# Gated cross-attention, then a quantised feed-forward block with residuals

A Trainium2 kernel in raw Bass, and a series of changes to it. Each change is traced through the code, then its result is given.

The batch is cut into groups of `GT` = 4 sequences, and every compute engine runs `step(n, front, mid, tail)`: attention and the first quantisation for group n, the hidden layer for group n - 1, the output projection for group n - 2. Steps 0 and 1 and the last two are unrolled, and a `Fori` loop runs those between. Most SBUF tiles, such as `x1`, `h_g`, `h_y` and `sum_y`, have one buffer of four slots, one per sequence, reused by each group, and PSUM holds the scores, transposes and matmul results. The SP queue loads the groups and stores `res`, Pool computes scales and residuals, ScalarE the activations, TensorE matmuls and transposes, and VectorE statistics and quantisation. Only semaphores order the engines, and, outside the set-up work, each wait names a cumulative count computed from the group index.

## The inputs

The reference program's inputs, by name, type and shape:

~~~text
x: float32 [16, 128, 256]
ctx_2048: float32 [16, 128, 256]
mask_BxS2_bk0: bool [16, 128]
g_xattn: float32 [1]
g_ffn: float32 [1]
L0_ffn_w1: float32 [1024, 256]
L0_ffn_b1: float32 [1024]
L0_ffn_ln_g: float32 [1024]
L0_ffn_ln_b: float32 [1024]
L0_ffn_w2: float32 [256, 1024]
L0_ffn_b2: float32 [256]
~~~

## The kernel

This version passes the check below.

~~~python
from contextlib import ExitStack
import concourse.bass as bass
from concourse import mybir
F32 = mybir.dt.float32
F16 = mybir.dt.float16
BF16 = mybir.dt.bfloat16
U8 = mybir.dt.uint8
ALU = mybir.AluOpType
ACT = mybir.ActivationFunctionType
AX = mybir.AxisListType
P = 128
GT = 4
PARTS = 3
ZB = 3
KB = 16
MAGIC = 1536.0
ROUND32 = 1.5 * 2.0 ** 23
EPS = 1e-5
CLIP = 1e-5
QMAX = 127.0
MASKED = 1e30
LOWEST = -1e28
def gated_xattn_ffn(nc, x, ctx, mask, g_x, g_f, w1, b1, ln_g, ln_b, w2, b2, out):
    B, S, D = x.shape
    F = w1.shape[0]
    assert S == P and ctx.shape[1] == P and B % GT == 0 and D == 2 * P and F % P == 0
    NG = B // GT
    DC = D // P
    FC = F // P
    HALF = F // 2
    SCALE = float(D) ** -0.5
    x_g = x.rearrange("(n t) s d -> n s t d", t=GT)
    ctx_g = ctx.rearrange("(n t) m d -> n m t d", t=GT)
    out_g = out.rearrange("(n h t) s d -> n h s t d", h=2, t=GT // 2)
    with ExitStack() as stack:
        def sb(name, shape, dt=F32):
            return stack.enter_context(nc.sbuf_tensor(name, shape, dt))
        def bank(name, shape, dt=F32):
            return stack.enter_context(nc.psum_tensor(name, shape, dt))
        def sem(name):
            return stack.enter_context(nc.semaphore(name))
        ident = sb("ident", [P, P])
        ident16 = sb("ident16", [P, P], F16)
        identb = sb("identb", [P, P], BF16)
        ones = sb("ones", [P, P])
        ones_row = sb("ones_row", [1, P], BF16)
        zero_g = sb("zero_g", [P, GT])
        eps_g = sb("eps_g", [P, GT])
        power_g = sb("power_g", [P, GT])
        scale_g = sb("scale_g", [P, GT])
        nscale_g = sb("nscale_g", [P, GT])
        over_f = sb("over_f", [P, GT])
        mask_u8 = sb("mask_u8", [1, B * P], U8)
        mask_row = sb("mask_row", [1, B * P], BF16)
        gates = sb("gates", [P, 2])
        tg = sb("tg", [P, 2])
        w1_in = sb("w1_in", [P, FC, D])
        w2_in = sb("w2_in", [P, DC, F])
        w1_q = sb("w1_q", [P, FC, D], BF16)
        w2_q = sb("w2_q", [P, DC, F], BF16)
        w1T = sb("w1T", [P, DC, F], BF16)
        w2T = sb("w2T", [P, FC, D], BF16)
        absum8 = sb("absum8", [P, 2, FC])
        absum = sb("absum", [P, 2])
        wmean = sb("wmean", [P, 2])
        winv = sb("winv", [P, 2])
        unit1 = sb("unit1", [P, 1])
        unit2 = sb("unit2", [P, 1])
        b1_in = sb("b1_in", [FC, P])
        b1_rest = sb("b1_rest", [FC, 2, P])
        b1_part = sb("b1_part", [FC, PARTS, P], BF16)
        round_c = sb("round_c", [P, 1])
        b1_rows = sb("b1_rows", [KB, F], BF16)
        lng = sb("lng", [P, F])
        lnb = sb("lnb", [P, F])
        b2_in = sb("b2_in", [P, D])
        b2g = sb("b2g", [P, D])
        x_in = sb("x_in", [P, GT, D])
        ctx_in = sb("ctx_in", [P, GT, D])
        x_st = sb("x_st", [P, GT, 6])
        x_mv = sb("x_mv", [P, GT, 2])
        x_c = sb("x_c", [P, GT, D])
        minus_g = sb("minus_g", [P, GT])
        x_nm = sb("x_nm", [P, GT])
        m_nm = sb("m_nm", [P, GT])
        ve = sb("ve", [P, GT])
        rstd = sb("rstd", [P, GT])
        rs = sb("rs", [P, GT])
        nrs = sb("nrs", [P, GT])
        xcT = sb("xcT", [P, GT, 4, P])
        smax = sb("smax", [P, GT])
        nbias = sb("nbias", [P, GT])
        probs = sb("probs", [P, GT, P])
        den = sb("den", [P, GT])
        den1 = sb("den1", [P, GT])
        rden = sb("rden", [P, GT])
        rgate = sb("rgate", [P, GT])
        probsT = sb("probsT", [P, GT, P])
        x1 = sb("x1", [P, GT, D])
        m_st = sb("m_st", [P, GT, 6])
        m_mv = sb("m_mv", [P, GT, 2])
        x1_c = sb("x1_c", [P, GT, D])
        amax1 = sb("amax1", [P, GT])
        ve1 = sb("ve1", [P, GT])
        rstd1 = sb("rstd1", [P, GT])
        rr1 = sb("rr1", [P, GT])
        ms1 = sb("ms1", [P, GT])
        ms1e = sb("ms1e", [P, GT])
        rrms1 = sb("rrms1", [P, GT])
        f1 = sb("f1", [P, GT])
        nm1 = sb("nm1", [P, GT])
        cl1 = sb("cl1", [P, GT])
        rc1 = sb("rc1", [P, GT])
        c1 = sb("c1", [P, GT])
        a1 = sb("a1", [P, GT])
        inv_a1 = sb("inv_a1", [P, GT])
        q1 = sb("q1", [P, GT, D], F16)
        qT = sb("qT", [P, GT, DC, P], BF16)
        r_part = sb("r_part", [P, GT, KB], BF16)
        r_rest1 = sb("r_rest1", [P, GT])
        r_rest2 = sb("r_rest2", [P, GT])
        rT = sb("rT", [KB, GT, P], BF16)
        h_s = sb("h_s", [P, GT, F])
        h_g = sb("h_g", [P, GT, F])
        h_y = sb("h_y", [P, GT, F])
        sum_h = sb("sum_h", [P, GT])
        nmu = sb("nmu", [P, GT])
        sum_v = sb("sum_v", [P, GT])
        ve_h = sb("ve_h", [P, GT])
        ve_h2 = sb("ve_h2", [P, GT])
        rstd_h = sb("rstd_h", [P, GT])
        sum_y = sb("sum_y", [P, GT])
        amax2 = sb("amax2", [P, GT])
        ms2 = sb("ms2", [P, GT])
        ms2e = sb("ms2e", [P, GT])
        rrms2 = sb("rrms2", [P, GT])
        nm2 = sb("nm2", [P, GT])
        cl2 = sb("cl2", [P, GT])
        rc2 = sb("rc2", [P, GT])
        c2 = sb("c2", [P, GT])
        a2 = sb("a2", [P, GT])
        q2 = sb("q2", [P, GT, F], F16)
        q2T = sb("q2T", [P, 2, FC, P], BF16)
        res = sb("res", [P, B, D])
        ps_z = bank("ps_z", [P, ZB, HALF])
        ps_q2 = bank("ps_q2", [P, FC, P], F16)
        ps_o = bank("ps_o", [P, 512])
        ps_f = bank("ps_f", [P, 3, 512])
        ps_s = ps_f[:, 2, :].rearrange("p (t m) -> p t m", t=GT)
        ps_pt = ps_f[:, 0, :].rearrange("p (t s) -> p t s", t=GT)
        ps_v = ps_f[:, 1:3, :].rearrange("p b (t d) -> p (b t) d", t=2)
        ps_q = ps_f[:, 0, :].bitcast(F16).rearrange("p (t c s) -> p t c s", t=GT, c=DC)
        ps_r = ps_f[:, 1, 0:GT * P // 2].bitcast(BF16).rearrange("p (t s) -> p t s", t=GT)
        ps_w = ps_z[:, 0:2, :].rearrange("p b f -> p (b f)").bitcast(BF16)
        ps_w2 = (ps_z[:, 2, :].bitcast(BF16), ps_q2[:, :, :].rearrange("p k s -> p (k s)").bitcast(BF16))
        ps_m = ps_o[:, 0:2]
        ld_small, ld_mask, ld_b1, ld_gates, ld_rows = (sem(s) for s in
            ("ld_small", "ld_mask", "ld_b1", "ld_gates", "ld_rows"))
        ld_w1, ld_w2, ld_x, ld_ctx = sem("ld_w1"), sem("ld_w2"), sem("ld_x"), sem("ld_ctx")
        s_const, s_ident = sem("s_const"), sem("s_ident")
        s_maskrow, s_b1 = sem("s_maskrow"), sem("s_b1")
        s_b1rows = sem("s_b1rows")
        s_wa, s_wsum, s_wmean, s_wr, s_wq = (sem(s) for s in ("s_wa", "s_wsum", "s_wmean", "s_wr", "s_wq"))
        s_wt, s_wT = sem("s_wt"), sem("s_wT")
        s_tanh, s_b2g = sem("s_tanh"), sem("s_b2g")
        gate_xs, gate_ms, gate_xc, gate_x1c = sem("gate_xs"), sem("gate_ms"), sem("gate_xc"), sem("gate_x1c")
        s_nmx, s_nm1 = sem("s_nmx"), sem("s_nm1")
        s_wabs2, s_wround, s_wunit, s_b1part = sem("s_wabs2"), sem("s_wround"), sem("s_wunit"), sem("s_b1part")
        s_xst, s_xmv, s_xc, s_ve, s_rstd, s_rs = (sem(s) for s in
            ("s_xst", "s_xmv", "s_xc", "s_ve", "s_rstd", "s_rs"))
        s_tp, s_xcT, s_sc, s_smax, s_nb, s_exp = (sem(s) for s in
            ("s_tp", "s_xcT", "s_sc", "s_smax", "s_nb", "s_exp"))
        s_pt, s_probsT, s_pv, s_den, s_x1 = (sem(s) for s in ("s_pt", "s_probsT", "s_pv", "s_den", "s_x1"))
        s_mst, s_mmv, s_x1c, s_amax1 = (sem(s) for s in ("s_mst", "s_mmv", "s_x1c", "s_amax1"))
        s_pool1, s_f1, s_k1, s_a1, s_inv = (sem(s) for s in ("s_pool1", "s_f1", "s_k1", "s_a1", "s_inv"))
        s_q1, s_q1t, s_qT, s_rp, s_rpart, s_rt, s_rT = (sem(s) for s in
            ("s_q1", "s_q1t", "s_qT", "s_rp", "s_rpart", "s_rt", "s_rT"))
        s_z, s_silu, s_res = sem("s_z"), sem("s_silu"), sem("s_res")
        s_gelu, s_nmu, s_sv, s_t, s_y, s_sy, s_amax2 = (sem(s) for s in
            ("s_gelu", "s_nmu", "s_sv", "s_t", "s_y", "s_sy", "s_amax2"))
        s_vh, s_rstdh, s_ms2, s_rrms2, s_k2, s_c2 = (sem(s) for s in
            ("s_vh", "s_rstdh", "s_ms2", "s_rrms2", "s_k2", "s_c2"))
        s_q2, s_q2t, s_q2T, s_o, s_out, st_out = (sem(s) for s in
            ("s_q2", "s_q2t", "s_q2T", "s_o", "s_out", "st_out"))
        block = stack.enter_context(nc.Block())
        def bcast(ap, n):
            return ap.unsqueeze(2).broadcast_to([P, GT, n])
        def schedule(eng, step):
            step(0, True, False, False)
            step(1, True, True, False)
            with eng.Fori(2, NG) as n:
                step(n, True, True, True)
            step(NG, False, True, True)
            step(NG + 1, False, False, True)
        def dyn(tile, at, size=1):
            return tile[:, at:at + size] if isinstance(at, int) else tile[:, bass.ds(at, size)]
        @block.sync
        def _(sp):
            def load(n):
                if not (isinstance(n, int) and n == 0):
                    sp.wait_ge(s_x1, n * GT)
                sp.dma_start(x_in[:, :, :], x_g[bass.ds(n, 1)].rearrange("o s t d -> (o s) t d")).then_inc(ld_x, 16)
                sp.dma_start(ctx_in[:, :, :], ctx_g[bass.ds(n, 1)].rearrange("o m t d -> (o m) t d")).then_inc(ld_ctx, 16)
            def store(n):
                for h in range(2):
                    sp.wait_ge(s_out, n * GT + 2 * h + 2)
                    sp.dma_start(out_g[bass.ds(n, 1), h].rearrange("o s t d -> (o s) t d"),
                                 dyn(res, n * GT + 2 * h, 2)).then_inc(st_out, 16)
            load(0)
            sp.dma_start(w1_in[:, :, :], w1.rearrange("(k p) d -> p k d", p=P)).then_inc(ld_w1, 16)
            sp.dma_start(w2_in[:, :, :], w2.rearrange("(k p) i -> p k i", p=P)).then_inc(ld_w2, 16)
            load(1)
            load(2)
            with sp.Fori(2, NG - 1) as n:
                store(n - 2)
                load(n + 1)
            for n in range(NG - 3, NG):
                store(n)
            sp.wait_ge(st_out, 16 * 2 * NG)
        @block.gpsimd
        def _(pool):
            pool.memset(ident[:, :], 0.0).then_inc(s_const, 1)
            pool.memset(ident16[:, :], 0.0).then_inc(s_const, 1)
            pool.memset(identb[:, :], 0.0).then_inc(s_const, 1)
            pool.wait_ge(s_const, 3)
            for m in (ident, ident16, identb):
                pool.affine_select(out=m[:, :], in_=m[:, :], compare_op=ALU.not_equal, fill=1.0, base=0,
                                   pattern=[[-1, P]], channel_multiplier=1).then_inc(s_ident, 1)
            pool.memset(ones[:, :], 1.0).then_inc(s_const, 1)
            pool.memset(ones_row[:, :], 1.0).then_inc(s_const, 1)
            for tile, value in ((zero_g, 0.0), (eps_g, EPS), (power_g, -0.5), (scale_g, SCALE),
                                (nscale_g, -SCALE), (over_f, 1.0 / F), (minus_g, -1.0)):
                pool.memset(tile[:, :], value).then_inc(s_const, 1)
            pool.memset(r_part[:, :, :], 0.0).then_inc(s_const, 1)
            pool.memset(b1_rows[:, :], 0.0).then_inc(s_const, 1)
            pool.wait_ge(s_const, 14)
            def masks():
                pool.wait_ge(ld_mask, 16)
                pool.tensor_scalar(mask_row[:, :], mask_u8[:, :], -1.0, MASKED, ALU.add, ALU.mult).then_inc(s_maskrow, 1)
            def bias_parts():
                pool.wait_ge(ld_b1, 16)
                pool.tensor_copy(b1_part[:, 0, :], b1_in[:, :]).then_inc(s_b1, 1)
                pool.wait_ge(s_b1, 1)
                pool.tensor_tensor(b1_rest[:, 0, :], b1_in[:, :], b1_part[:, 0, :], ALU.subtract).then_inc(s_b1, 1)
                pool.wait_ge(s_b1, 2)
                pool.tensor_copy(b1_part[:, 1, :], b1_rest[:, 0, :]).then_inc(s_b1, 1)
                pool.wait_ge(s_b1, 3)
                pool.tensor_tensor(b1_rest[:, 1, :], b1_rest[:, 0, :], b1_part[:, 1, :], ALU.subtract).then_inc(s_b1, 1)
                pool.wait_ge(s_b1, 4)
                pool.tensor_copy(b1_part[:, 2, :], b1_rest[:, 1, :]).then_inc(s_b1part, 1)
                pool.wait_ge(s_tanh, 1)
                pool.wait_ge(ld_small, 16 * 3)
                pool.tensor_scalar(b2g[:, :], b2_in[:, :], tg[:, 1:2], 0.0, ALU.mult, ALU.add).then_inc(s_b2g, 1)
            def centre_x(n):
                pool.wait_ge(s_xmv, n + 1)
                pool.tensor_tensor(x_nm[:, :], x_mv[:, :, 0], minus_g[:, :], ALU.mult).then_inc(s_nmx, 1)
                pool.wait_ge(s_nmx, n + 1).then_inc(gate_xc, 1)
                for t in range(GT):
                    pool.tensor_scalar(x_c[:, t, :], x_in[:, t, :], x_nm[:, t:t + 1], 1.0, ALU.add, ALU.mult)\
                        .then_inc(s_xc, 1)
            def powers_x(n):
                pool.wait_ge(s_xmv, n + 1)
                pool.tensor_tensor(ve[:, :], x_mv[:, :, 1], eps_g[:, :], ALU.add).then_inc(s_ve, 1)
                pool.wait_ge(s_ve, n + 1)
                pool.tensor_tensor(rstd[:, :], ve[:, :], power_g[:, :], ALU.pow).then_inc(s_rstd, 1)
                pool.wait_ge(s_rstd, n + 1)
                pool.tensor_tensor(rs[:, :], rstd[:, :], scale_g[:, :], ALU.mult)
                pool.tensor_tensor(nrs[:, :], rstd[:, :], nscale_g[:, :], ALU.mult).then_inc(s_rs, 1)
            def centre_x1(n):
                pool.wait_ge(s_mmv, n + 1)
                pool.tensor_tensor(m_nm[:, :], m_mv[:, :, 0], minus_g[:, :], ALU.mult).then_inc(s_nm1, 1)
                pool.wait_ge(s_nm1, n + 1).then_inc(gate_x1c, 1)
                for t in range(GT):
                    pool.tensor_scalar(x1_c[:, t, :], x1[:, t, :], m_nm[:, t:t + 1], 1.0, ALU.add, ALU.mult)\
                        .then_inc(s_x1c, 1)
            def powers_x1(n):
                steps = 6
                pool.wait_ge(s_mmv, n + 1)
                pool.tensor_tensor(ve1[:, :], m_mv[:, :, 1], eps_g[:, :], ALU.add).then_inc(s_pool1, 1)
                pool.wait_ge(s_pool1, n * steps + 1)
                pool.tensor_tensor(rstd1[:, :], ve1[:, :], power_g[:, :], ALU.pow).then_inc(s_pool1, 1)
                pool.wait_ge(s_pool1, n * steps + 2)
                pool.tensor_tensor(rr1[:, :], rstd1[:, :], rstd1[:, :], ALU.mult).then_inc(s_pool1, 1)
                pool.wait_ge(s_pool1, n * steps + 3)
                pool.tensor_tensor(ms1[:, :], rr1[:, :], m_mv[:, :, 1], ALU.mult).then_inc(s_pool1, 1)
                pool.wait_ge(s_pool1, n * steps + 4)
                pool.tensor_tensor(ms1e[:, :], ms1[:, :], eps_g[:, :], ALU.add).then_inc(s_pool1, 1)
                pool.wait_ge(s_pool1, n * steps + 5)
                pool.tensor_tensor(rrms1[:, :], ms1e[:, :], power_g[:, :], ALU.pow).then_inc(s_pool1, 1)
                pool.wait_ge(s_pool1, n * steps + 6)
                pool.tensor_tensor(f1[:, :], rrms1[:, :], rstd1[:, :], ALU.mult).then_inc(s_f1, 1)
            def inverse_parts(n):
                steps = 4
                pool.wait_ge(s_inv, n + 1)
                pool.tensor_tensor(r_part[:, :, 0:3], bcast(inv_a1[:, :], PARTS), bcast(zero_g[:, :], PARTS),
                                   ALU.add).then_inc(s_rp, 1)
                pool.wait_ge(s_rp, n * steps + 1)
                pool.tensor_tensor(r_rest1[:, :], inv_a1[:, :], r_part[:, :, 0], ALU.subtract).then_inc(s_rp, 1)
                pool.wait_ge(s_rp, n * steps + 2)
                pool.tensor_tensor(r_part[:, :, 3:6], bcast(r_rest1[:, :], PARTS), bcast(zero_g[:, :], PARTS),
                                   ALU.add).then_inc(s_rp, 1)
                pool.wait_ge(s_rp, n * steps + 3)
                pool.tensor_tensor(r_rest2[:, :], r_rest1[:, :], r_part[:, :, 3], ALU.subtract).then_inc(s_rp, 1)
                pool.wait_ge(s_rp, n * steps + 4)
                pool.tensor_tensor(r_part[:, :, 6:9], bcast(r_rest2[:, :], PARTS), bcast(zero_g[:, :], PARTS),
                                   ALU.add).then_inc(s_rpart, 1)
            def residual(n):
                for t in range(GT):
                    pool.tensor_tensor(dyn(res, n * GT + t), x1[:, t:t + 1, :], b2g[:, :].unsqueeze(1), ALU.add)\
                        .then_inc(s_res, 1)
            def powers_h(n):
                pool.wait_ge(s_sv, (n + 1) * GT)
                pool.tensor_tensor(ve_h[:, :], sum_v[:, :], over_f[:, :], ALU.mult).then_inc(s_vh, 1)
                pool.wait_ge(s_vh, n * 2 + 1)
                pool.tensor_tensor(ve_h2[:, :], ve_h[:, :], eps_g[:, :], ALU.add).then_inc(s_vh, 1)
                pool.wait_ge(s_vh, n * 2 + 2)
                pool.tensor_tensor(rstd_h[:, :], ve_h2[:, :], power_g[:, :], ALU.pow).then_inc(s_rstdh, 1)
            def powers_y(n):
                pool.wait_ge(s_sy, (n + 1) * GT)
                pool.tensor_tensor(ms2[:, :], sum_y[:, :], over_f[:, :], ALU.mult).then_inc(s_ms2, 1)
                pool.wait_ge(s_ms2, n * 2 + 1)
                pool.tensor_tensor(ms2e[:, :], ms2[:, :], eps_g[:, :], ALU.add).then_inc(s_ms2, 1)
                pool.wait_ge(s_ms2, n * 2 + 2)
                pool.tensor_tensor(rrms2[:, :], ms2e[:, :], power_g[:, :], ALU.pow).then_inc(s_rrms2, 1)
            def step(n, front, mid, tail):
                if front:
                    centre_x(n)
                if tail:
                    powers_y(n - 2)
                if front:
                    powers_x(n)
                if isinstance(n, int) and n == 0:
                    masks()
                    bias_parts()
                if front:
                    centre_x1(n)
                    powers_x1(n)
                    inverse_parts(n)
                if mid:
                    powers_h(n - 1)
                if front:
                    residual(n)
            schedule(pool, step)
        @block.scalar
        def _(act):
            act.dma_start(gates[:, 0:1], g_x.rearrange("(a n) -> a n", a=1).partition_broadcast(P)).then_inc(ld_gates, 16)
            act.dma_start(gates[:, 1:2], g_f.rearrange("(a n) -> a n", a=1).partition_broadcast(P)).then_inc(ld_gates, 16)
            act.dma_start(mask_u8[:, :], mask.rearrange("b m -> (b m)").rearrange("(a n) -> a n", a=1)).then_inc(ld_mask, 16)
            act.dma_start(b1_in[:, :], b1.rearrange("(k p) -> k p", p=P)).then_inc(ld_b1, 16)
            act.dma_start(b2_in[:, :], b2.rearrange("(a n) -> a n", a=1).partition_broadcast(P)).then_inc(ld_small, 16)
            act.dma_start(lng[:, :], ln_g.rearrange("(a n) -> a n", a=1).partition_broadcast(P)).then_inc(ld_small, 16)
            act.dma_start(lnb[:, :], ln_b.rearrange("(a n) -> a n", a=1).partition_broadcast(P)).then_inc(ld_small, 16)
            act.wait_ge(ld_gates, 32)
            act.activation(tg[:, :], gates[:, :], ACT.Tanh).then_inc(s_tanh, 1)
            def abs_w2():
                act.wait_ge(ld_w2, 16)
                for i in range(4):
                    act.activation(h_s[:, i // 2, (i % 2) * HALF:(i % 2 + 1) * HALF],
                                   w2_in[:, i // 2, (i % 2) * HALF:(i % 2 + 1) * HALF],
                                   ACT.Abs, accum_out=absum8[:, 1, i:i + 1]).then_inc(s_wabs2, 1)
            def round_weights():
                act.wait_ge(s_wunit, 1)
                for i, w_in in enumerate((w1_in, w2_in)):
                    flat = w_in[:, :, :].rearrange("p a b -> p (a b)")
                    act.activation(flat, flat, ACT.Identity, scale=winv[:, i:i + 1], bias=round_c[:, 0:1])\
                       .then_inc(s_wround, 1)
            def bias_rows():
                act.wait_ge(s_b1part, 1)
                for i in range(PARTS):
                    for j in range(PARTS):
                        act.dma_start(b1_rows[PARTS * i + j:PARTS * i + j + 1, :].rearrange("o (k p) -> o k p", p=P),
                                      b1_part[:, j, :]).then_inc(ld_rows, 16)
            def copy_xc(n, t):
                act.wait_ge(s_tp, n * GT + t + 1)
                act.activation(xcT[:, t, :, :].rearrange("p a b -> p (a b)"), ps_f[:, t % 2, :], ACT.Copy)\
                   .then_inc(s_xcT, 1)
            def softmax(n):
                act.wait_ge(s_nb, n + 1)
                for t in range(GT):
                    act.activation(probs[:, t, :], ps_s[:, t, :], ACT.Exp, bias=nbias[:, t:t + 1],
                                   scale=rs[:, t:t + 1], accum_out=den[:, t:t + 1]).then_inc(s_exp, 1)
            def copy_probs(n):
                act.wait_ge(s_pt, n + 1)
                act.activation(probsT[:, :, :], ps_pt, ACT.Copy).then_inc(s_probsT, 1)
            def silu(n, t):
                for h in range(2):
                    i = 2 * t + h
                    act.wait_ge(s_z, n * GT * 2 + i + 1)
                    act.activation(h_s[:, t, h * HALF:(h + 1) * HALF], ps_z[:, i % ZB, :], ACT.Silu,
                                   scale=a1[:, t:t + 1]).then_inc(s_silu, 1)
            def gelu(n, t):
                act.wait_ge(s_silu, (n * GT + t + 1) * 2)
                act.activation(h_g[:, t, :], h_s[:, t, :], ACT.Gelu, accum_out=sum_h[:, t:t + 1]).then_inc(s_gelu, 1)
            def variance(n, t):
                act.wait_ge(s_nmu, n + 1)
                act.activation(h_s[:, t, :], h_g[:, t, :], ACT.Square, bias=nmu[:, t:t + 1],
                               accum_out=sum_v[:, t:t + 1]).then_inc(s_sv, 1)
            def square(n, t):
                act.wait_ge(s_y, n * GT + t + 1)
                act.activation(h_g[:, t, :], h_y[:, t, :], ACT.Square, accum_out=sum_y[:, t:t + 1]).then_inc(s_sy, 1)
            def step(n, front, mid, tail):
                if mid:
                    silu(n - 1, 0)
                    silu(n - 1, 1)
                if front:
                    copy_xc(n, 0)
                if mid:
                    silu(n - 1, 2)
                if front:
                    copy_xc(n, 1)
                if mid:
                    silu(n - 1, 3)
                if front:
                    copy_xc(n, 2)
                    copy_xc(n, 3)
                if isinstance(n, int) and n == 0:
                    abs_w2()
                if front:
                    softmax(n)
                    copy_probs(n)
                if isinstance(n, int) and n == 0:
                    round_weights()
                    bias_rows()
                if mid:
                    for t in range(GT):
                        gelu(n - 1, t)
                    for t in range(GT):
                        variance(n - 1, t)
                    for t in range(GT):
                        square(n - 1, t)
            schedule(act, step)
        @block.tensor
        def _(pe):
            def weight_sums():
                pe.wait_ge(s_wsum, 1)
                pe.matmul(ps_m, ones[:, :], absum[:, :], start=True, stop=True).then_inc(s_wmean, 1)
            def turn_weights():
                pe.wait_ge(s_wq, 1)
                for k in range(FC):
                    for c in range(DC):
                        last = pe.transpose(ps_w[:, c * F + k * P:c * F + (k + 1) * P], w1_q[:, k, c * P:(c + 1) * P],
                                            identb[:, :])
                last.then_inc(s_wt, 1)
                pe.wait_ge(s_wq, 2)
                for k in range(FC):
                    for c in range(DC):
                        at = (k * DC + c) * P
                        last = pe.transpose(ps_w2[at // F][:, at % F:at % F + P], w2_q[:, c, k * P:(k + 1) * P],
                                            identb[:, :])
                last.then_inc(s_wt, 1)
            def turn(n, t):
                if t == 0:
                    pe.wait_ge(ld_ctx, 16 * (n + 1))
                    if not (isinstance(n, int) and n == 0):
                        pe.wait_ge(s_qT, n)
                        pe.wait_ge(s_rT, n)
                pe.wait_ge(s_xc, n * GT + t + 1)
                if t >= 2:
                    pe.wait_ge(s_xcT, n * GT + t - 1)
                for c in range(DC):
                    pe.transpose(ps_f[:, t % 2, c * P:(c + 1) * P], x_c[:, t, c * P:(c + 1) * P], ident[:, :])
                for c in range(DC):
                    last = pe.transpose(ps_f[:, t % 2, (2 + c) * P:(3 + c) * P], ctx_in[:, t, c * P:(c + 1) * P],
                                        ident[:, :])
                last.then_inc(s_tp, 1)
            def scores(n, t):
                pe.wait_ge(s_xcT, n * GT + t + 1)
                pe.matmul(ps_s[:, t, :], xcT[:, t, 0, :], xcT[:, t, 2, :], start=True, stop=False)
                pe.matmul(ps_s[:, t, :], xcT[:, t, 1, :], xcT[:, t, 3, :], start=False, stop=False)
                pe.matmul(ps_s[:, t, :], ones_row[:, :], dyn(mask_row, (n * GT + t) * P, P), start=False, stop=True)\
                  .then_inc(s_sc, 1)
            def turn_probs(n):
                for t in range(GT):
                    pe.wait_ge(s_exp, n * GT + t + 1)
                    last = pe.transpose(ps_pt[:, t, :], probs[:, t, :], ident[:, :])
                last.then_inc(s_pt, 1)
            def read_out(n):
                pe.wait_ge(s_probsT, n + 1)
                for t in range(GT):
                    pe.matmul(ps_v[:, t, :], probsT[:, t, :], ctx_in[:, t, :], start=True, stop=True).then_inc(s_pv, 1)
            def quantised(n):
                for t in range(GT):
                    pe.wait_ge(s_q1, n * GT + t + 1)
                    for c in range(DC):
                        last = pe.transpose(ps_q[:, t, c, :], q1[:, t, c * P:(c + 1) * P], ident16[:, :])
                last.then_inc(s_q1t, 1)
                pe.wait_ge(s_rpart, n + 1)
                for t in range(GT):
                    last = pe.transpose(ps_r[0:KB, t, :], r_part[:, t, :], identb[:, :])
                last.then_inc(s_rt, 1)
            def hidden(n, t):
                if t == 0:
                    pe.wait_ge(s_qT, n + 1)
                    pe.wait_ge(s_rT, n + 1)
                for h in range(2):
                    i = 2 * t + h
                    if i >= ZB:
                        pe.wait_ge(s_silu, n * GT * 2 + i - ZB + 1)
                    elif not (isinstance(n, int) and n == 0):
                        pe.wait_ge(s_silu, n * GT * 2)
                    z = ps_z[:, i % ZB, :]
                    for c in range(DC):
                        pe.matmul(z, qT[:, t, c, :], w1T[:, c, h * HALF:(h + 1) * HALF], start=(c == 0), stop=False)
                    pe.matmul(z, rT[:, t, :], b1_rows[:, h * HALF:(h + 1) * HALF], start=False, stop=True)\
                      .then_inc(s_z, 1)
            def turn_q2(n, t):
                pe.wait_ge(s_q2, n * GT + t + 1)
                if t:
                    pe.wait_ge(s_q2T, n * GT + t)
                for k in range(FC):
                    last = pe.transpose(ps_q2[:, k, :], q2[:, t, k * P:(k + 1) * P], ident16[:, :])
                last.then_inc(s_q2t, 1)
            def result(n, t):
                pe.wait_ge(s_q2T, n * GT + t + 1)
                if t:
                    pe.wait_ge(s_out, n * GT + t)
                for k in range(FC):
                    last = pe.matmul(ps_o[:, 0:D], q2T[:, t % 2, k, :], w2T[:, k, :], start=(k == 0), stop=(k == FC - 1))
                last.then_inc(s_o, 1)
            def step(n, front, mid, tail):
                first = isinstance(n, int) and n == 0
                for t in range(GT):
                    if mid:
                        hidden(n - 1, t)
                    if front:
                        turn(n, t)
                        if first and t == 0:
                            pe.wait_ge(s_maskrow, 1)
                        if t:
                            scores(n, t - 1)
                    if tail:
                        turn_q2(n - 2, t)
                        result(n - 2, t)
                if front:
                    scores(n, GT - 1)
                if first:
                    weight_sums()
                if front:
                    turn_probs(n)
                    read_out(n)
                if first:
                    turn_weights()
                if front:
                    quantised(n)
                if first:
                    pe.wait_ge(ld_rows, 16 * PARTS * PARTS)
                    pe.wait_ge(s_wT, 3)
            pe.wait_ge(s_const, 14)
            pe.wait_ge(s_ident, 3)
            schedule(pe, step)
        @block.vector
        def _(dve):
            def x_stats(n):
                dve.wait_ge(ld_x, 16 * (n + 1))
                for t in range(GT):
                    last = dve.bn_stats(x_st[:, t, :], x_in[:, t, :])
                last.then_inc(s_xst, 1)
                dve.wait_ge(s_xst, n + 1).then_inc(gate_xs, 1)
                for t in range(GT):
                    last = dve.bn_aggr(x_mv[:, t, :], x_st[:, t, :])
                last.then_inc(s_xmv, 1)
            def row_max(n):
                dve.wait_ge(s_sc, (n + 1) * GT)
                dve.tensor_reduce(smax[:, :], ps_s, AX.X, ALU.max).then_inc(s_smax, 1)
                dve.wait_ge(s_rs, n + 1)
                dve.wait_ge(s_smax, n + 1)
                dve.scalar_tensor_tensor(out=nbias[:, :], in0=smax[:, :], scalar=LOWEST, in1=nrs[:, :],
                                         op0=ALU.max, op1=ALU.mult).then_inc(s_nb, 1)
            def gate(n):
                dve.wait_ge(s_exp, (n + 1) * GT)
                dve.tensor_scalar(den1[:, :], den[:, :], 0.5, None, ALU.max).then_inc(s_den, 1)
                dve.wait_ge(s_den, n * 3 + 1)
                dve.reciprocal(rden[:, :], den1[:, :]).then_inc(s_den, 1)
                dve.wait_ge(s_den, n * 3 + 2)
                dve.tensor_scalar(rgate[:, :], rden[:, :], tg[:, 0:1], None, ALU.mult).then_inc(s_den, 1)
            def attended(n):
                dve.wait_ge(s_den, n * 3 + 3)
                if not (isinstance(n, int) and n == 0):
                    dve.wait_ge(s_res, n * GT)
                for t in range(GT):
                    dve.wait_ge(s_pv, n * GT + 2 * (t // 2) + 2)
                    dve.scalar_tensor_tensor(out=x1[:, t, :], in0=ps_v[:, t, :], scalar=rgate[:, t:t + 1],
                                             in1=x_in[:, t, :], op0=ALU.mult, op1=ALU.add).then_inc(s_x1, 1)
                dve.wait_ge(s_x1, (n + 1) * GT)
                for t in range(GT):
                    last = dve.bn_stats(m_st[:, t, :], x1[:, t, :])
                last.then_inc(s_mst, 1)
                dve.wait_ge(s_mst, n + 1).then_inc(gate_ms, 1)
                for t in range(GT):
                    last = dve.bn_aggr(m_mv[:, t, :], m_st[:, t, :])
                last.then_inc(s_mmv, 1)
            def row_max1(n):
                dve.wait_ge(s_x1c, (n + 1) * GT)
                dve.tensor_reduce(amax1[:, :], x1_c[:, :, :], AX.X, ALU.max, apply_absolute_value=True).then_inc(s_amax1, 1)
            def scales1(n):
                dve.wait_ge(s_f1, n + 1)
                dve.wait_ge(s_amax1, n + 1)
                dve.tensor_tensor(nm1[:, :], amax1[:, :], f1[:, :], ALU.mult).then_inc(s_k1, 1)
                dve.wait_ge(s_k1, n * 3 + 1)
                dve.tensor_scalar(cl1[:, :], nm1[:, :], CLIP, None, ALU.max).then_inc(s_k1, 1)
                dve.wait_ge(s_k1, n * 3 + 2)
                dve.reciprocal(rc1[:, :], cl1[:, :]).then_inc(s_k1, 1)
                if not (isinstance(n, int) and n == 0):
                    dve.wait_ge(s_silu, n * GT * 2)
                else:
                    dve.wait_ge(s_wunit, 1)
                dve.tensor_scalar(a1[:, :], cl1[:, :], unit1[:, 0:1], None, ALU.mult).then_inc(s_a1, 1)
                dve.wait_ge(s_k1, n * 3 + 3)
                dve.scalar_tensor_tensor(out=c1[:, :], in0=rc1[:, :], scalar=QMAX, in1=f1[:, :],
                                         op0=ALU.mult, op1=ALU.mult).then_inc(s_a1, 1)
                dve.wait_ge(s_a1, n * 2 + 1)
                dve.reciprocal(inv_a1[:, :], a1[:, :]).then_inc(s_inv, 1)
            def quantise1(n):
                dve.wait_ge(s_a1, n * 2 + 2)
                for t in range(GT):
                    dve.tensor_scalar(q1[:, t, :], x1_c[:, t, :], c1[:, t:t + 1], MAGIC, ALU.mult, ALU.add).then_inc(s_q1, 1)
            def copy1(n):
                dve.wait_ge(s_q1t, n + 1)
                dve.tensor_scalar(qT[:, :, :, :].rearrange("p t c s -> p (t c s)"),
                                  ps_q.rearrange("p t c s -> p (t c s)"), MAGIC, None, ALU.subtract)\
                   .then_inc(s_qT, 1)
                dve.wait_ge(s_rt, n + 1)
                dve.tensor_copy(rT[:, :, :], ps_r[0:KB, :, :]).then_inc(s_rT, 1)
            def mean(n):
                dve.wait_ge(s_gelu, (n + 1) * GT)
                dve.tensor_scalar(nmu[:, :], sum_h[:, :], -1.0 / F, None, ALU.mult).then_inc(s_nmu, 1)
            def norm(n, t):
                dve.wait_ge(s_nmu, n + 1)
                dve.scalar_tensor_tensor(out=h_y[:, t, :], in0=h_g[:, t, :], scalar=nmu[:, t:t + 1], in1=lng[:, :],
                                         op0=ALU.add, op1=ALU.mult).then_inc(s_t, 1)
            def norm2(n, t):
                dve.wait_ge(s_rstdh, n + 1)
                dve.wait_ge(s_t, n * GT + t + 1)
                dve.scalar_tensor_tensor(out=h_y[:, t, :], in0=h_y[:, t, :], scalar=rstd_h[:, t:t + 1], in1=lnb[:, :],
                                         op0=ALU.mult, op1=ALU.add).then_inc(s_y, 1)
            def row_max2(n, t):
                dve.wait_ge(s_y, n * GT + t + 1)
                dve.tensor_reduce(amax2[:, t:t + 1], h_y[:, t, :], AX.X, ALU.max, apply_absolute_value=True)\
                   .then_inc(s_amax2, 1)
            def scales2(n):
                dve.wait_ge(s_rrms2, n + 1)
                dve.wait_ge(s_amax2, (n + 1) * GT)
                dve.tensor_tensor(nm2[:, :], amax2[:, :], rrms2[:, :], ALU.mult).then_inc(s_k2, 1)
                dve.wait_ge(s_k2, n * 3 + 1)
                dve.tensor_scalar(cl2[:, :], nm2[:, :], CLIP, None, ALU.max).then_inc(s_k2, 1)
                dve.wait_ge(s_k2, n * 3 + 2)
                dve.reciprocal(rc2[:, :], cl2[:, :]).then_inc(s_k2, 1)
                dve.tensor_scalar(a2[:, :], cl2[:, :], unit2[:, 0:1], None, ALU.mult).then_inc(s_c2, 1)
                dve.wait_ge(s_k2, n * 3 + 3)
                dve.scalar_tensor_tensor(out=c2[:, :], in0=rc2[:, :], scalar=QMAX, in1=rrms2[:, :],
                                         op0=ALU.mult, op1=ALU.mult).then_inc(s_c2, 1)
            def quantise2(n, t):
                dve.wait_ge(s_c2, n * 2 + 2)
                dve.tensor_scalar(q2[:, t, :], h_y[:, t, :], c2[:, t:t + 1], MAGIC, ALU.mult, ALU.add).then_inc(s_q2, 1)
            def copy2(n, t):
                dve.wait_ge(s_q2t, n * GT + t + 1)
                if t >= 2:
                    dve.wait_ge(s_o, n * GT + t - 1)
                dve.tensor_scalar(q2T[:, t % 2, :, :].rearrange("p k s -> p (k s)"),
                                  ps_q2[:, :, :].rearrange("p k s -> p (k s)"), MAGIC, None, ALU.subtract)\
                   .then_inc(s_q2T, 1)
            def finish(n, t):
                dve.wait_ge(s_o, n * GT + t + 1)
                dve.wait_ge(s_res, n * GT + t + 1)
                at = dyn(res, n * GT + t)
                dve.scalar_tensor_tensor(out=at, in0=ps_o[:, 0:D].unsqueeze(1), scalar=a2[:, t:t + 1],
                                         in1=at, op0=ALU.mult, op1=ALU.add).then_inc(s_out, 1)
            def abs_w1():
                dve.wait_ge(ld_w1, 16)
                dve.tensor_reduce(absum8[:, 0, :], w1_in[:, :, :], AX.X, ALU.add, apply_absolute_value=True).then_inc(s_wa, 1)
            def weight_scales():
                dve.wait_ge(s_wabs2, 4)
                dve.wait_ge(s_wa, 1)
                dve.tensor_reduce(absum[:, 0:1], absum8[:, 0, :], AX.X, ALU.add)
                dve.tensor_reduce(absum[:, 1:2], absum8[:, 1, 0:4], AX.X, ALU.add).then_inc(s_wsum, 1)
                dve.wait_ge(s_wmean, 1)
                dve.tensor_scalar(wmean[:, :], ps_m, 1.0 / (F * D), CLIP, ALU.mult, ALU.max).then_inc(s_wa, 1)
                dve.wait_ge(s_wa, 2)
                dve.tensor_scalar(unit1[:, :], wmean[:, 0:1], 1.0 / QMAX, None, ALU.mult)
                dve.wait_ge(s_tanh, 1)
                dve.tensor_scalar(unit2[:, :], wmean[:, 1:2], 1.0 / QMAX, tg[:, 1:2], ALU.mult, ALU.mult)
                dve.reciprocal(winv[:, :], wmean[:, :]).then_inc(s_wunit, 1)
            def clip_weights(i):
                dve.wait_ge(s_wround, i + 1)
                w_in, w_q = ((w1_in, w1_q), (w2_in, w2_q))[i]
                dve.tensor_scalar(w_q[:, :, :].rearrange("p a b -> p (a b)"), w_in[:, :, :].rearrange("p a b -> p (a b)"),
                                  ROUND32, 1.0, ALU.subtract, ALU.min).then_inc(s_wq, 1)
            def copy_weights():
                dve.wait_ge(s_wt, 1)
                dve.tensor_scalar(w1T[:, :, :].rearrange("p a b -> p (a b)"), ps_w, -1.0, None, ALU.max).then_inc(s_wT, 1)
                dve.wait_ge(s_wt, 2)
                w2T_flat = w2T[:, :, :].rearrange("p a b -> p (a b)")
                for i in range(2):
                    dve.tensor_scalar(w2T_flat[:, i * F:(i + 1) * F], ps_w2[i], -1.0, None, ALU.max).then_inc(s_wT, 1)
            def step(n, front, mid, tail):
                m, k = n - 1, n - 2
                first = isinstance(n, int) and n == 0
                if front:
                    x_stats(n)
                if first:
                    dve.memset(round_c[:, :], ROUND32)
                    abs_w1()
                if tail:
                    scales2(k)
                    quantise2(k, 0)
                    quantise2(k, 1)
                    copy2(k, 0)
                    quantise2(k, 2)
                    copy2(k, 1)
                    finish(k, 0)
                    quantise2(k, 3)
                    copy2(k, 2)
                    finish(k, 1)
                    copy2(k, 3)
                    finish(k, 2)
                if front:
                    row_max(n)
                if tail:
                    finish(k, 3)
                if first:
                    weight_scales()
                if front:
                    gate(n)
                    attended(n)
                if first:
                    clip_weights(0)
                    clip_weights(1)
                if mid:
                    if isinstance(n, int) and n == 1:
                        dve.wait_ge(ld_small, 16 * 3)
                    mean(m)
                    norm(m, 0)
                    norm(m, 1)
                if front:
                    row_max1(n)
                if mid:
                    norm(m, 2)
                if front:
                    scales1(n)
                    quantise1(n)
                if first:
                    copy_weights()
                if mid:
                    norm(m, 3)
                    norm2(m, 0)
                if front:
                    copy1(n)
                if mid:
                    row_max2(m, 0)
                    norm2(m, 1)
                    row_max2(m, 1)
                    norm2(m, 2)
                    row_max2(m, 2)
                    norm2(m, 3)
                    row_max2(m, 3)
            schedule(dve, step)
_INS = ['x', 'ctx_2048', 'mask_BxS2_bk0', 'g_xattn', 'g_ffn', 'L0_ffn_w1', 'L0_ffn_b1', 'L0_ffn_ln_g', 'L0_ffn_ln_b',
        'L0_ffn_w2', 'L0_ffn_b2']
def kernel(**inputs):
    import numpy as _np
    import concourse.bacc as _bacc
    from concourse import mybir as _mybir
    from concourse.bass_utils import run_bass_kernel_spmd as _run
    nc = _bacc.Bacc("TRN2", target_bir_lowering=False, num_devices=1)
    arrays, args = {}, []
    for name in _INS:
        a = _np.ascontiguousarray(inputs[name])
        arrays[f"in_{name}_dram"] = a
        args.append(nc.dram_tensor(f"in_{name}_dram", a.shape, _mybir.dt.from_np(a.dtype), kind="ExternalInput").ap())
    shape = inputs['x'].shape
    args.append(nc.dram_tensor("out_0_dram", shape, _mybir.dt.float32, kind="ExternalOutput").ap())
    gated_xattn_ffn(nc, *args)
    r = _run(nc, [arrays], core_ids=[0])
    return r.results[0]["out_0_dram"]
~~~

## The check

Each version is built for the chip and then run in the instruction-level simulator with its race detector on. The run must end, and the outputs must be finite and agree with the reference within bounds. A version can fail by a data race (a PSUM bank conflict among them), a semaphore race, a deadlock, NaN or inf, wrong values, a read of memory that it has not written, or a refusal by the build. The simulator fills memory that was never written with NaN and refuses most reads of bytes that still belong to an earlier tile.

## Change 1, to the kernel above

This one passes the check and is taken as given; some later changes start from it.

~~~diff
--- before.py
+++ after.py
@@ -325,10 +325,9 @@
             def step(n, front, mid, tail):
                 if front:
                     centre_x(n)
+                    powers_x(n)
                 if tail:
                     powers_y(n - 2)
-                if front:
-                    powers_x(n)
                 if isinstance(n, int) and n == 0:
                     masks()
                     bias_parts()
~~~

## Change 2, on top of change 1

~~~diff
--- before.py
+++ after.py
@@ -326,6 +326,8 @@
                 if front:
                     centre_x(n)
                     powers_x(n)
+                if mid:
+                    residual(n - 1)
                 if tail:
                     powers_y(n - 2)
                 if isinstance(n, int) and n == 0:
@@ -334,11 +336,10 @@
                 if front:
                     centre_x1(n)
                     powers_x1(n)
-                    inverse_parts(n)
                 if mid:
                     powers_h(n - 1)
                 if front:
-                    residual(n)
+                    inverse_parts(n)
             schedule(pool, step)
         @block.scalar
         def _(act):
@@ -388,6 +389,8 @@
                     act.activation(h_s[:, t, h * HALF:(h + 1) * HALF], ps_z[:, i % ZB, :], ACT.Silu,
                                    scale=a1[:, t:t + 1]).then_inc(s_silu, 1)
             def gelu(n, t):
+                if t == 0 and not (isinstance(n, int) and n == 0):
+                    act.wait_ge(s_sy, n * GT)
                 act.wait_ge(s_silu, (n * GT + t + 1) * 2)
                 act.activation(h_g[:, t, :], h_s[:, t, :], ACT.Gelu, accum_out=sum_h[:, t:t + 1]).then_inc(s_gelu, 1)
             def variance(n, t):
@@ -398,26 +401,23 @@
                 act.wait_ge(s_y, n * GT + t + 1)
                 act.activation(h_g[:, t, :], h_y[:, t, :], ACT.Square, accum_out=sum_y[:, t:t + 1]).then_inc(s_sy, 1)
             def step(n, front, mid, tail):
+                first = isinstance(n, int) and n == 0
                 if mid:
                     silu(n - 1, 0)
-                    silu(n - 1, 1)
-                if front:
-                    copy_xc(n, 0)
-                if mid:
-                    silu(n - 1, 2)
-                if front:
-                    copy_xc(n, 1)
-                if mid:
-                    silu(n - 1, 3)
-                if front:
-                    copy_xc(n, 2)
-                    copy_xc(n, 3)
-                if isinstance(n, int) and n == 0:
+                for t in range(GT):
+                    if mid and t:
+                        silu(n - 1, t)
+                    if front:
+                        copy_xc(n, t)
+                if tail:
+                    for t in range(GT):
+                        square(n - 2, t)
+                if first:
                     abs_w2()
                 if front:
                     softmax(n)
                     copy_probs(n)
-                if isinstance(n, int) and n == 0:
+                if first:
                     round_weights()
                     bias_rows()
                 if mid:
@@ -527,16 +527,25 @@
                             pe.wait_ge(s_maskrow, 1)
                         if t:
                             scores(n, t - 1)
-                    if tail:
-                        turn_q2(n - 2, t)
-                        result(n - 2, t)
                 if front:
                     scores(n, GT - 1)
                 if first:
                     weight_sums()
+                if tail:
+                    turn_q2(n - 2, 0)
+                    turn_q2(n - 2, 1)
+                    result(n - 2, 0)
                 if front:
                     turn_probs(n)
+                if tail:
+                    turn_q2(n - 2, 2)
+                    result(n - 2, 1)
+                if front:
                     read_out(n)
+                if tail:
+                    turn_q2(n - 2, 3)
+                    result(n - 2, 2)
+                    result(n - 2, 3)
                 if first:
                     turn_weights()
                 if front:
@@ -700,27 +709,34 @@
                     dve.memset(round_c[:, :], ROUND32)
                     abs_w1()
                 if tail:
+                    for t in range(GT):
+                        norm2(k, t)
+                    row_max2(k, 0)
+                    row_max2(k, 1)
+                if front:
+                    row_max(n)
+                if tail:
+                    row_max2(k, 2)
+                    row_max2(k, 3)
                     scales2(k)
-                    quantise2(k, 0)
-                    quantise2(k, 1)
+                    for t in range(GT):
+                        quantise2(k, t)
+                if tail:
                     copy2(k, 0)
-                    quantise2(k, 2)
                     copy2(k, 1)
                     finish(k, 0)
-                    quantise2(k, 3)
+                if first:
+                    weight_scales()
+                if front:
+                    gate(n)
+                if tail:
                     copy2(k, 2)
                     finish(k, 1)
+                if front:
+                    attended(n)
+                if tail:
                     copy2(k, 3)
                     finish(k, 2)
-                if front:
-                    row_max(n)
-                if tail:
-                    finish(k, 3)
-                if first:
-                    weight_scales()
-                if front:
-                    gate(n)
-                    attended(n)
                 if first:
                     clip_weights(0)
                     clip_weights(1)
@@ -730,6 +746,8 @@
                     mean(m)
                     norm(m, 0)
                     norm(m, 1)
+                if tail:
+                    finish(k, 3)
                 if front:
                     row_max1(n)
                 if mid:
@@ -741,17 +759,8 @@
                     copy_weights()
                 if mid:
                     norm(m, 3)
-                    norm2(m, 0)
                 if front:
                     copy1(n)
-                if mid:
-                    row_max2(m, 0)
-                    norm2(m, 1)
-                    row_max2(m, 1)
-                    norm2(m, 2)
-                    row_max2(m, 2)
-                    norm2(m, 3)
-                    row_max2(m, 3)
             schedule(dve, step)
 _INS = ['x', 'ctx_2048', 'mask_BxS2_bk0', 'g_xattn', 'g_ffn', 'L0_ffn_w1', 'L0_ffn_b1', 'L0_ffn_ln_g', 'L0_ffn_ln_b',
         'L0_ffn_w2', 'L0_ffn_b2']
~~~

The change defers `residual`, `norm2` and `row_max2` by a step, adds a tail `square(n - 2)` loop and an `s_sy` wait in `gelu`, and spreads the `turn_q2`-to-`finish` chain through the step. Two things are to be checked: whether `attended` overwrites `x1` only after `residual` has read it, and whether `s_sy` rises by `GT` per group, as `powers_y` and `gelu` count it.

Pool's `residual(n - 1)` runs once per group, since `inverse_parts(n)` took the place of `residual(n)`. In step n it raises `s_res` from 4(n - 1) to 4n, and it stands before any Pool wait on `attended(n)`. `attended(n)` waits for `s_res` at 4n before its first write, so `x1` is overwritten only after it was read.

ScalarE's `step` gains `square(n - 2, t)` under `tail` and keeps `square(n - 1, t)` under `mid`, so each group is squared twice and `s_sy` gains 8. For group 0 the `mid` loop of step 1 brings `s_sy` to 4 once `norm2(0, t)` has run. `powers_y(0)` in step 2 waits for exactly 4 and reads all of `sum_y`. In that step ScalarE, past `copy_xc(2, 3)`, runs the `tail` `square(0, 0)`, whose `s_y` wait at 1 is already met, and writes `sum_y[:, 0:1]`. Its newest knowledge of Pool is `centre_x(2)`, through `s_tp`, while `powers_y(0)` comes after `powers_x(2)` and `residual(1)`. Write and read are unordered: a data race. The doubled count would also release `powers_y(1)` at 8 before group 1 is squared.

Verdict: it fails with a data race.

Result: the version failed with a data race.

~~~text
RaceCondition: Single-core race (core 0)
WRITE(sum_y) without proper synchronization with prior op READ(sum_y) which is Pool instruction #102, but this WRITE is only synchronized with Pool instructions through #93.
Prior Instruction I-291 :  PL TensorTensor wait:S[s_sy]>=R[Pool_tmp_255] out=[dt.float32@ms2_set:[[4, 128], [1, 4]]] in=[dt.float32@sum_y_set:[[4, 128], [1, 4]], dt.float32@over_f_set:[[4, 128], [1, 4]]] op=AluOpType.mult  update:S[s_ms2]++1
Current Instruction I-562 : ACT Activation wait:S[s_y]>=R[Activation_tmp_559] out=[dt.float32@h_g_set:[[4096, 128], [1, 1024]], dt.float32@sum_y_set:[[4, 128], [1, 1]]] in=[dt.float32@h_y_set:[[4096, 128], [1, 1024]], 0, 1, 0] func=ActivationFunctionType.Square  update:S[s_sy]++1
~~~

## Change 3, on top of change 1

~~~diff
--- before.py
+++ after.py
@@ -326,6 +326,8 @@
                 if front:
                     centre_x(n)
                     powers_x(n)
+                if mid:
+                    residual(n - 1)
                 if tail:
                     powers_y(n - 2)
                 if isinstance(n, int) and n == 0:
@@ -334,11 +336,10 @@
                 if front:
                     centre_x1(n)
                     powers_x1(n)
-                    inverse_parts(n)
                 if mid:
                     powers_h(n - 1)
                 if front:
-                    residual(n)
+                    inverse_parts(n)
             schedule(pool, step)
         @block.scalar
         def _(act):
@@ -388,6 +389,8 @@
                     act.activation(h_s[:, t, h * HALF:(h + 1) * HALF], ps_z[:, i % ZB, :], ACT.Silu,
                                    scale=a1[:, t:t + 1]).then_inc(s_silu, 1)
             def gelu(n, t):
+                if t == 0 and not (isinstance(n, int) and n == 0):
+                    act.wait_ge(s_sy, n * GT)
                 act.wait_ge(s_silu, (n * GT + t + 1) * 2)
                 act.activation(h_g[:, t, :], h_s[:, t, :], ACT.Gelu, accum_out=sum_h[:, t:t + 1]).then_inc(s_gelu, 1)
             def variance(n, t):
@@ -398,26 +401,23 @@
                 act.wait_ge(s_y, n * GT + t + 1)
                 act.activation(h_g[:, t, :], h_y[:, t, :], ACT.Square, accum_out=sum_y[:, t:t + 1]).then_inc(s_sy, 1)
             def step(n, front, mid, tail):
+                first = isinstance(n, int) and n == 0
                 if mid:
                     silu(n - 1, 0)
-                    silu(n - 1, 1)
-                if front:
-                    copy_xc(n, 0)
-                if mid:
-                    silu(n - 1, 2)
-                if front:
-                    copy_xc(n, 1)
-                if mid:
-                    silu(n - 1, 3)
-                if front:
-                    copy_xc(n, 2)
-                    copy_xc(n, 3)
-                if isinstance(n, int) and n == 0:
+                for t in range(GT):
+                    if mid and t:
+                        silu(n - 1, t)
+                    if front:
+                        copy_xc(n, t)
+                if tail:
+                    for t in range(GT):
+                        square(n - 2, t)
+                if first:
                     abs_w2()
                 if front:
                     softmax(n)
                     copy_probs(n)
-                if isinstance(n, int) and n == 0:
+                if first:
                     round_weights()
                     bias_rows()
                 if mid:
@@ -425,8 +425,6 @@
                         gelu(n - 1, t)
                     for t in range(GT):
                         variance(n - 1, t)
-                    for t in range(GT):
-                        square(n - 1, t)
             schedule(act, step)
         @block.tensor
         def _(pe):
@@ -527,16 +525,25 @@
                             pe.wait_ge(s_maskrow, 1)
                         if t:
                             scores(n, t - 1)
-                    if tail:
-                        turn_q2(n - 2, t)
-                        result(n - 2, t)
                 if front:
                     scores(n, GT - 1)
                 if first:
                     weight_sums()
+                if tail:
+                    turn_q2(n - 2, 0)
+                    turn_q2(n - 2, 1)
+                    result(n - 2, 0)
                 if front:
                     turn_probs(n)
+                if tail:
+                    turn_q2(n - 2, 2)
+                    result(n - 2, 1)
+                if front:
                     read_out(n)
+                if tail:
+                    turn_q2(n - 2, 3)
+                    result(n - 2, 2)
+                    result(n - 2, 3)
                 if first:
                     turn_weights()
                 if front:
@@ -700,27 +707,34 @@
                     dve.memset(round_c[:, :], ROUND32)
                     abs_w1()
                 if tail:
+                    for t in range(GT):
+                        norm2(k, t)
+                    row_max2(k, 0)
+                    row_max2(k, 1)
+                if front:
+                    row_max(n)
+                if tail:
+                    row_max2(k, 2)
+                    row_max2(k, 3)
                     scales2(k)
-                    quantise2(k, 0)
-                    quantise2(k, 1)
+                    for t in range(GT):
+                        quantise2(k, t)
+                if tail:
                     copy2(k, 0)
-                    quantise2(k, 2)
                     copy2(k, 1)
                     finish(k, 0)
-                    quantise2(k, 3)
+                if first:
+                    weight_scales()
+                if front:
+                    gate(n)
+                if tail:
                     copy2(k, 2)
                     finish(k, 1)
+                if front:
+                    attended(n)
+                if tail:
                     copy2(k, 3)
                     finish(k, 2)
-                if front:
-                    row_max(n)
-                if tail:
-                    finish(k, 3)
-                if first:
-                    weight_scales()
-                if front:
-                    gate(n)
-                    attended(n)
                 if first:
                     clip_weights(0)
                     clip_weights(1)
@@ -730,6 +744,8 @@
                     mean(m)
                     norm(m, 0)
                     norm(m, 1)
+                if tail:
+                    finish(k, 3)
                 if front:
                     row_max1(n)
                 if mid:
@@ -741,17 +757,8 @@
                     copy_weights()
                 if mid:
                     norm(m, 3)
-                    norm2(m, 0)
                 if front:
                     copy1(n)
-                if mid:
-                    row_max2(m, 0)
-                    norm2(m, 1)
-                    row_max2(m, 1)
-                    norm2(m, 2)
-                    row_max2(m, 2)
-                    norm2(m, 3)
-                    row_max2(m, 3)
             schedule(dve, step)
 _INS = ['x', 'ctx_2048', 'mask_BxS2_bk0', 'g_xattn', 'g_ffn', 'L0_ffn_w1', 'L0_ffn_b1', 'L0_ffn_ln_g', 'L0_ffn_ln_b',
         'L0_ffn_w2', 'L0_ffn_b2']
~~~

The change runs `residual`, `norm2`, `row_max2` and `square` one step later, adds an `s_sy` wait to `gelu`, and interleaves the `turn_q2`-to-`finish` chain with attention. Two things are to be checked: whether `gelu` overwrites `h_g` only after the previous group's `norm` and `square` are done, and whether the `s_q2T`, `s_o`, `s_out` and `s_exp` waits can all be met in the new order.

`norm(n - 1, t)` reads `h_g` and raises `s_t`. `norm2(n - 1, t)` waits for that count and raises `s_y`, and `square(n - 1, t)` waits for `s_y`, overwrites `h_g` with squares and raises `s_sy`. `square` is called only under `tail`, so `s_sy` gains 4 per group. `gelu(n, 0)` waits for `s_sy` at 4n, which means all four squares of group n - 1, and through them all four `norm` reads, are complete.

With k = n - 2, the vector engine issues `row_max(n)` before any `copy2(k, t)`, so group n's `s_exp` does not depend on group k's projection. `copy2(k, 0)` releases `turn_q2(k, 1)` and `result(k, 0)`, which release `copy2(k, 1)` and `finish(k, 0)`. Those supply `s_q2T` and `s_out` for `turn_q2(k, 2)` and `result(k, 1)`, after `turn_probs(n)`. `copy2(k, 2)` and `finish(k, 1)` precede `attended(n)`, and TensorE's `read_out(n)` precedes `turn_q2(k, 3)`. `result(k, 3)` takes `copy2(k, 3)` and `finish(k, 2)`, whose inputs `turn_q2(k, 3)` and `result(k, 2)` are issued earlier. `finish(k, 3)` comes last. Each wait has its source ahead of it.

Verdict: it passes the check.

Result: the version passed the check.

## Change 4, on top of change 3

~~~diff
--- before.py
+++ after.py
@@ -744,8 +744,6 @@
                     mean(m)
                     norm(m, 0)
                     norm(m, 1)
-                if tail:
-                    finish(k, 3)
                 if front:
                     row_max1(n)
                 if mid:
@@ -757,8 +755,17 @@
                     copy_weights()
                 if mid:
                     norm(m, 3)
+                    norm2(m, 0)
                 if front:
                     copy1(n)
+                if mid:
+                    row_max2(m, 0)
+                    norm2(m, 1)
+                    row_max2(m, 1)
+                    norm2(m, 2)
+                    row_max2(m, 2)
+                    norm2(m, 3)
+                    row_max2(m, 3)
             schedule(dve, step)
 _INS = ['x', 'ctx_2048', 'mask_BxS2_bk0', 'g_xattn', 'g_ffn', 'L0_ffn_w1', 'L0_ffn_b1', 'L0_ffn_ln_g', 'L0_ffn_ln_b',
         'L0_ffn_w2', 'L0_ffn_b2']
~~~

On the vector engine, the change removes the `finish(k, 3)` call after `norm(m, 1)` and adds `norm2(m, t)` and `row_max2(m, t)` calls around and after `copy1(n)`. Two things are to be checked: whether each `h_y` tile receives `norm2` once, with `s_y` rising by `GT` per group, and whether `s_out` reaches every count that `result` and `store` wait for.

In step 1 the added calls run `norm2(0, t)` and bring `s_y` to 4. In step 2 the `tail` loop, unchanged, runs `norm2(k, t)` on group 0 again, with `h_y` as both `in0` and `out`. The scale and shift are applied twice, and `s_y` gains 8 per group. Directly after the loop `row_max2(0, 0)` waits for `s_y` at 1, a count that step 1 supplied. It reads `h_y[:, 0, :]`, which the second `norm2(0, 0)` has just been issued to write. The newest of its own work that the vector engine has awaited is `s_xst` at 3, the last `bn_stats` of `x_stats(2)`, issued before that write. The Trainium skill's VectorE page says that the drain does not make a same-engine read-after-write safe and that AWS's compiler treats one as needing a semaphore; no awaited count covers this write, so this is a data race.

The removed `finish(k, 3)` was its only call, so `s_out` gains 3 per group. Where there is a group 3 to load, `store(0)` waits for `s_out` at 4 with 3 present and `load(3)` stands behind it, while `x_stats(3)`, ahead of `finish(1, 0)` on the vector engine, waits for that load: a deadlock. The race, in step 2, is met first.

Verdict: it fails with a data race.

Result: the version failed with a data race.

~~~text
RaceCondition: Single-core race (core 0)
READ(h_y) without proper synchronization with prior op WRITE(h_y) which is DVE instruction #111, but this READ is only synchronized with DVE instructions through #106.
Prior Instruction I-1534 : DVE TensorScalarPtr wait:S[s_t]>=R[DVE_tmp_1531] out=[dt.float32@h_y_set:[[4096, 128], [1, 1024]]] in=[dt.float32@h_y_set:[[4096, 128], [1, 1024]], dt.float32@rstd_h_set:[[4, 128], [1, 1]], dt.float32@lnb_set:[[1024, 128], [1, 1024]]] op0=AluOpType.mult reverse0=False op1=AluOpType.add reverse1=False apply_transpose=False is_tensor_scalar_addr=False is_scalar_tensor_tensor=True is_tensor_tensor_scan=False negate_second_output=False  update:S[s_y]++1
[cut]
~~~
